# A change to a kernel

A Trainium2 kernel in raw Bass. Each change is traced through the code before it is run; then its result is given, and at the end why.

## The inputs

From the reference program:

~~~python
kernel_name = 'mk_vit_tower_cls_d2_tok_img512_r4_6244b1'
~~~

The reference program's inputs, by name, type and shape:

~~~text
x: float32 [32, 3, 64, 64]
cls_tok: float32 [1, 1, 128]
L0_tok_W: float32 [128, 768]
L0_tok_b: float32 [128]
L0_attn_wq: complex64 [8, 16, 16]
L0_attn_wk: complex64 [8, 16, 16]
L0_attn_wv: complex64 [8, 16, 16]
L0_attn_w1: complex64 [128, 128]
L0_attn_w2: complex64 [128, 128]
L0_attn_gn_scale: float32 [128]
L0_attn_gn_bias: float32 [128]
L0_ffn_gate_w: float32 [8, 128]
L0_ffn_gate_b: float32 [8]
L0_ffn_sw1: float32 [2, 512, 128]
L0_ffn_sb1: float32 [2, 512]
L0_ffn_sw2: float32 [2, 128, 512]
L0_ffn_sb2: float32 [2, 128]
L0_ffn_rw1: float32 [8, 512, 128]
L0_ffn_rb1: float32 [8, 512]
L0_ffn_rw2: float32 [8, 128, 512]
L0_ffn_rb2: float32 [8, 128]
L1_attn_w_qkv: float32 [128, 1536]
L1_attn_b_qkv: float32 [1536]
L1_attn_th1: float32 [8, 8]
L1_attn_th2: float32 [8, 8]
L1_attn_w_out: float32 [512, 128]
L1_attn_b_out: float32 [128]
L1_ffn_Wg: float32 [128, 32]
L1_ffn_W1: float32 [32, 128, 128]
L1_ffn_b1: float32 [32, 128]
L1_ffn_W2: float32 [32, 128, 128]
L1_ffn_b2: float32 [32, 128]
~~~

## The kernel

This version passes the check below. Parts that the changes do not touch are left out, as marked.

~~~python
from contextlib import ExitStack
import numpy as np
import concourse.bass as bass
from concourse import mybir
F32 = mybir.dt.float32
I32 = mybir.dt.int32
U32 = mybir.dt.uint32
F32R = mybir.dt.float32r
BF16 = mybir.dt.bfloat16
ALU = mybir.AluOpType
ACT = mybir.ActivationFunctionType
AX = mybir.AxisListType
B, S, D = 32, 17, 128
T = B * S
IMGS = 7
GT = IMGS * S
G = -(-T // GT)
KC = 6
H, E16 = 8, 16
EA, FF, FC = 10, 512, 4
NS = 2
ER = EA - NS
BS = 128
NB = (2 * T + ER * (BS - 1)) // BS
QUADS = NB // 4
REGION = 1024
REGION_BITS = 10
ROOMS = 64 * BS
RW = D + 4
SPARE = 16 * BS
RING = 3
WRING = 8
NX = 8
STEPS = 4
# ... lines 35 to 42 left out
HALF = T // 2
GRPS = 8
PER = B // GRPS
Q = 32
TP = T + Q - S
BATCH = 2
BATCHES = GRPS // BATCH
A_BANKS = (2, 3, 6, 7)
DOTS_BANK = (0, 1, 0, 1)
OUT_BANK = (0, 3, 0, 3, 0)
FOLD_BANK = (0, 3)
EM = 32
CAP = int(np.ceil(1.25 * 2 * T / EM))
PAIRS = EM // 2
ROOM = 64
TAKEN = 48
WHOLE = 112
WHOLE_LAST = 64
STRIDE = 1024
PIECES = ((0, 2), (2, 8), (8, PAIRS))
# ... lines 63 to 68 stand in the diff
VG_BANKS = (5, 6, 7, 5, 6)
EPS = 1e-5
def rows(g):
    return min(GT, T - g * GT)
def cols(g):
    return slice(g * GT, g * GT + rows(g))
def build(nc, dram, out):
    with ExitStack() as ctx:
        def sb(name, shape, dt=F32):
            return ctx.enter_context(nc.sbuf_tensor(name, shape, dt))
        def sb_in(scope, name, shape, dt=F32):
            return scope.enter_context(nc.sbuf_tensor(name, shape, dt))
        def sem(name):
            return ctx.enter_context(nc.semaphore(name))
        ps = ctx.enter_context(nc.psum_tensor("ps", [128, 8, 512], F32))
        ident = sb("ident", [128, 128])
        gate_w = sb("gate_w", [128, ER])
        gate_b = sb("gate_b", [1, ER])
        iota = sb("iota", [GT, EM])
        route_c = sb("route_c", [GT, STEPS + ER * ER + NX])
# ... lines 89 to 92 left out
        sb2_all = sb("sb2_all", [GT, NS, D])
        pair_ids = sb("pair_ids", [GT, 2 * G], I32)
        spare_row = sb("spare_row", [128, NB], U32)
# ... lines 96 to 99 left out
        b1_cols = sb("b1_cols", [128, NS * FC])
# ... lines 101 to 111 left out
        before = sb("before", [GT, GT], BF16)
# ... lines 113 to 141 left out
        place_of = sb("place_of", [GT, 2, EM])
        slot_rank = sb("slot_rank", [GT, G, 2])
        first_slot = sb("first_slot", [GT, G, 2])
        own_slot = sb("own_slot", [GT, G, 2])
        slot = sb("slot", [GT, G, 2], U32)
        gap = sb("gap", [GT, G, 2])
        gap_sum = sb("gap_sum", [GT, G])
        pair_w2 = sb("pair_w2", [GT, G, 2])
        carried = sb("carried", [GT, G])
# ... lines 151 to 156 stand in the diff
        with ExitStack() as experts0:
            w1_s = sb_in(experts0, "w1_s", [128, NS, FF])
            w2_s = sb_in(experts0, "w2_s", [128, NS, FC, D])
            w_ring = sb_in(experts0, "w_ring", [128, WRING, WIDE])
        m1 = sb("m1", [128, EM, D])
        m2 = sb("m2", [128, EM, D])
        o2_tok = sb("o2_tok", [GT, G, 2, D])
        ymoe = sb("ymoe", [GT, G, D])
        moe_b2 = sb("moe_b2", [128, PAIRS, D])
        xb2 = sb("xb2", [128, PAIRS, RW])
        with ExitStack() as retention:
# ... lines 168 to 173 left out
            w_ret_out = sb_in(retention, "w_ret_out", [128, D])
# ... lines 175 to 179 left out
            centre_w = sb_in(retention, "centre_w", [128, D // 2])
# ... lines 181 to 204 left out
            m_x = sb_in(hidden0, "m_x", [128, H, D])
            w_f = sb_in(hidden0, "w_f", [128, H, D])
        with ExitStack() as attention1:
            keysT = sb_in(attention1, "keysT", [128, H, T])
            heldT = sb_in(attention1, "heldT", [128, H, T])
            xq = sb_in(attention1, "xq", [128, GRPS, D])
            sm_e = sb_in(attention1, "sm_e", [128, GRPS, H, S])
            probsT = sb_in(attention1, "probsT", [128, GRPS, H, Q])
# ... lines 213 to 223 stand in the diff
        loaded, landed = {}, {}
        for names in together:
            shared_sem = sem("ld_" + names[0])
            for n in names:
                loaded[n], landed[n] = shared_sem, 16 * len(names)
        for n in small:
            if n not in loaded:
                loaded[n], landed[n] = sem("ld_" + n), 16
# ... lines 232 to 236 left out
        dve_step = sem("dve_step")
# ... lines 238 to 327 left out
        gap_ready = sem("gap_ready")
        gap_exp = sem("gap_exp")
        scattered2 = sem("scattered2")
        x2_loaded = [sem(f"x2_loaded{p}") for p in range(len(PIECES))]
        x2_turned = sem("x2_turned")
        x2T_ready = sem("x2T_ready")
        up2_done = sem("up2_done")
        hid2_ready = sem("hid2_ready")
        down2_done = sem("down2_done")
# ... lines 337 to 342 stand in the diff
        result_ready = sem("result_ready")
        stored = sem("stored")
        rooms = nc.dram_tensor("rooms", (ROOMS, RW), F32).ap()
        rooms2 = nc.dram_tensor("rooms2", (EM * STRIDE, RW), F32).ap()
        x_rows = nc.dram_tensor("x_rows", (TP, D), F32).ap()
        o_rows = nc.dram_tensor("o_rows", (SPARE + 2 * T, D), F32).ap()
        thresholds = route_c[:, 0:STEPS]
        below = route_c[:, STEPS:STEPS + ER * ER].rearrange("p (a b) -> p a b", a=ER)
        block_step = route_c[:, STEPS + ER * ER:]
# ... lines 352 to 354 left out
        def pair_rows():
            return o_rows[SPARE:, :].rearrange("(t k) d -> t (k d)", k=2)
# ... lines 357 to 369 left out
        def here(eng, *names):
            for n in names:
                eng.wait_ge(loaded[n], landed[n])
# ... lines 373 to 375 left out
        def _(sp):
            def load(name, dst, src):
                sp.dma_start(dst, src).then_inc(loaded[name], 16)
            for c in range(KC):
                sp.dma_start(patchesT[:, c, :], dram["patchesT"][:, c, :]).then_inc(patches_loaded[c], 16)
            load("ident", ident[:], dram["ident"])
            load("w_proj", w_proj[:], dram["w_proj"])
            load("w_vg", w_vg[:], dram["w_vg"])
            load("decay", decay[:], dram["decay"])
            load("centre_w", centre_w[:], dram["centre_w"])
            load("w_ret_out", w_ret_out[:], dram["w_ret_out"])
            for name, tile in (("gate_w", gate_w), ("gate_b", gate_b), ("iota", iota), ("route_c", route_c),
                               ("b1_cols", b1_cols),
                               ("pair_ids", pair_ids), ("spare_row", spare_row)):
                load(name, tile[:], dram[name])
            load("sb2_all", sb2_all[:].rearrange("p e d -> p (e d)"), dram["sb2_all"].partition_broadcast(GT))
            sp.dma_start(w1_s[:], dram["w1_s"]).then_inc(shared_loaded, 16)
            sp.wait_ge(zeroed, 1)
            for at, n in [(e * REGION, 5) for e in range(ER)] + [((ER - 1) * REGION + 5 * BS, 3)]:
                sp.dma_start(rooms[at:at + n * BS, :].rearrange("(p r) d -> p (r d)", p=BS),
                             zeros[:, 0:n * RW]).then_inc(rooms_zero, 16)
            sp.dma_start(w2_s[:], dram["w2_s"]).then_inc(shared_loaded, 16)
            load("b2_all", b2_all[:].rearrange("p e d -> p (e d)"), dram["b2_all"].partition_broadcast(128))
            load("w_t", w_t[:], dram["w_t"])
            load("w_out", w_out[:], dram["w_out"])
            load("th1_q", th1_q[:], dram["th1_q"])
            load("th2_v", th2_v[:], dram["th2_v"])
            load("b_out", b_out[:], dram["b_out"].partition_broadcast(GT))
            load("router_w", router_w[:], dram["router_w"])
            load("moe_b1", moe_b1[:], dram["moe_b1"])
            sp.dma_start(rooms2.rearrange("(e r) d -> e r d", e=EM)[:, 0:TAKEN, :].rearrange("e r d -> e (r d)").rearrange(
                "e (a c) -> e a c", a=12), zeros[0:EM, 0:TAKEN * RW // 12].unsqueeze(1).to_broadcast([EM, 12, TAKEN * RW // 12])
                         ).then_inc(rooms2_zero, 16)
            sp.dma_start(x_rows[T:TP, :], zeros[0:TP - T, 0:D]).then_inc(x_stored, 16)
            for b in range(ER):
                sp.dma_start(w_ring[:, b, :], dram["w_routed"][:, b, :]).then_inc(w_landed[b], 16)
            sp.wait_ge(scattered, 16 * 2 * G)
            for b in range(ER):
                sp.dma_start(xb[:, b, :], rooms[b * REGION:b * REGION + BS, :]).then_inc(xb_loaded[b], 16)
            sp.wait_ge(tables_ready, 2)
            for b in range(ER, NB):
                at = sp.value_load(room_at[0:1, b - ER:b - ER + 1], min_val=0, max_val=ROOMS - BS)
                own = nc.s_assert_within(at >> REGION_BITS, 0, ER - 1,
                                         skip_runtime_bounds_check_because="rows start below ER * REGION")
                sp.wait_ge(block_down, b - WRING + 1)
                sp.dma_start(xb[:, b, :], rooms[bass.ds(at, BS), :]).then_inc(xb_loaded[b - ER], 16)
                sp.dma_start(w_ring[:, b % WRING, :], dram["w_routed"][:, bass.ds(own, 1), :].rearrange(
                    "p a f -> p (a f)")).then_inc(w_landed[b % WRING], 16)
            sp.wait_ge(o_scattered, 16 * NB)
            for g in range(G):
                load_main(sp, o_tok, o_loaded[g], g)
            for g in range(G):
                sp.wait_ge(xn_ready, 2 * G + g + 1)
                sp.dma_start(x_rows[g * GT:g * GT + rows(g), :], xn[0:rows(g), g, :]).then_inc(x_stored, 16)
# ... lines 430 to 435 stand in the diff
                sp.dma_start(moe_b2[ROOM * half:ROOM * half + ROOM].rearrange("p j d -> p (j d)"),
                             dram["moe_b2"][half].partition_broadcast(ROOM)).then_inc(moe_b2_loaded, 16)
            expert_rows = rooms2.rearrange("(j two r) d -> two r j d", two=2, r=STRIDE)
            sp.wait_ge(xb2_zero, 1)
            sp.wait_ge(scattered2, 16 * 2 * G)
            for p, (first, past_) in enumerate(PIECES):
# ... lines 442 to 448 stand in the diff
            for g in (0, 2):
                sp.wait_ge(result_ready, g + 1)
                sp.dma_start(out[g * GT:g * GT + rows(g), :], ymoe[0:rows(g), g, :]).then_inc(stored, 16)
            sp.wait_ge(result_ready, G)
            sp.dma_start(out[LAST * GT:LAST * GT + WHOLE_LAST, :], ymoe[0:WHOLE_LAST, LAST, :]).then_inc(stored, 16)
            sp.wait_ge(stored, 16 * (G + 1))
        @blk.gpsimd
        def _(pool):
            def load(name, dst, src):
                pool.dma_start(dst, src).then_inc(loaded[name], 16)
# ... lines 459 to 472 left out
            load("embed_rows", embed_rows[:], dram["embed_rows"])
            load("embed_ind", embed_ind[:], dram["embed_ind"])
            load("parity", parity[:], dram["parity"])
# ... lines 476 to 482 left out
            load("gn_scale", gn_scale[:], dram["gn_scale"].partition_broadcast(GT))
            load("gn_bias", gn_bias[:], dram["gn_bias"].partition_broadcast(GT))
            load("before", before[:], dram["before"])
            load("ones", ones[:], dram["ones"])
            load("room_base", room_base[:], dram["room_base"])
            pool.wait_ge(zeroed, 1)
            rstd(0)
            def gates(g):
                n = rows(g)
                pool.wait_ge(silu_ready, g + 1)
                nc.gpsimd.tensor_tensor(gate_s[0:n, g, :], gate[0:n, g, :], gn_scale[0:n, :],
                                        ALU.mult).then_inc(gates_ready, 1)
                nc.gpsimd.tensor_tensor(gate_o[0:n, g, :], gate[0:n, g, :], gn_bias[0:n, :],
                                        ALU.mult).then_inc(gates_ready, 1)
# ... lines 497 to 513 left out
            here(pool, "gn_scale", "gn_bias")
# ... lines 515 to 517 left out
            here(pool, "pair_ids")
            nc.gpsimd.tensor_copy(xm[:, :, :, D:D + 1].bitcast(I32).rearrange("p g k a -> p (g k) a"),
                                  pair_ids[:].unsqueeze(2)).then_inc(ids_ready, 1)
# ... lines 521 to 536 left out
                        rooms2[:], bass.IndirectOffsetOnAxis(ap=slot[0:n, g, k:k + 1], axis=0),
                        xm[0:n, g, k, :], None).then_inc(scattered2, 16)
            def spread_rows2(j):
                past_ = ROOM + TAKEN
                pool.wait_ge(o2_ready, j + 1)
                nc.gpsimd.indirect_dma_start(
                    o_rows[:], bass.IndirectOffsetOnAxis(ap=result_row2[0:past_, j:j + 1], axis=0),
                    o2_sb[0:past_, j, :], None).then_inc(o2_scattered, 16)
            pool.wait_ge(rooms2_zero, 16)
# ... lines 546 to 552 stand in the diff
            def turn_out(layer, groups=range(G)):
                for g in groups:
                    act.wait_ge(xn_turned, layer * G + g + 1)
                    nc.scalar.copy(xT[:, cols(g)], ps[:, TURN_BANK[layer] + g % 2, 0:rows(g)]).then_inc(xT_ready, 1)
            for c in range(KC):
                act.dma_start(patch_w[:, c, :], dram["patch_w"][:, c, :]).then_inc(patches_loaded[c], 16)
            act.wait_ge(embed_done, 1)
            nc.scalar.copy(embed_tile[:], ps[0:GT, 5, 0:D]).then_inc(rows_out, 1)
            here(act, "w_proj")
# ... lines 562 to 586 left out
            def head_root(g):
                n = rows(g)
                act.wait_ge(gn_inv_ready, g + 1)
                own = slice(g * H, (g + 1) * H)
                nc.scalar.activation(gn_rstd[0:n, own], gn_inv[0:n, own], ACT.Sqrt).then_inc(grstd_ready, 1)
# ... lines 592 to 639 left out
            def first_hidden(u, ups):
                act.wait_ge(up_done, ups)
                at = 256 * (u % 2)
                nc.scalar.activation(hid_s[:, u // FC, u % FC, 0:FRONT], ps[:, FIRST_BANK[u], at:at + FRONT],
                                     ACT.Gelu, bias=b1_cols[:, u:u + 1]).then_inc(hid_ready, 1)
            def rest_hidden(u, ups):
                act.wait_ge(up_done, ups)
                nc.scalar.activation(hid_s[:, u // FC, u % FC, FRONT:T], ps[:, u % 4, 0:T - FRONT],
                                     ACT.Gelu, bias=b1_cols[:, u:u + 1]).then_inc(hid_ready, 1)
# ... lines 649 to 685 left out
            def exponents(b):
                act.wait_ge(dots_read, b + 1)
                own = sm_e[:, BATCH * b:BATCH * b + BATCH]
                nc.scalar.activation(own, own, ACT.Exp).then_inc(sme_ready, 1)
# ... lines 690 to 747 left out
            nc.scalar.activation(gap[:], gap[:], ACT.Exp).then_inc(gap_exp, 1)
            here(act, "moe_b1")
            def rectified(j):
                act.wait_ge(up2_done, j + 1)
                for half in range(2):
                    e = 2 * j + half
                    at = 2 * ROOM * half + ROOM * half
                    nc.scalar.activation(hid2[:, e, :], ps[:, 2 + j % 2, at:at + ROOM],
# ... lines 756 to 762 stand in the diff
            for g in (1, 3):
                act.wait_ge(result_ready, g + 1)
                act.dma_start(out[g * GT:g * GT + rows(g), :], ymoe[0:rows(g), g, :]).then_inc(stored, 16)
            act.wait_ge(result_ready, G)
            act.dma_start(out[LAST * GT + WHOLE_LAST:T, :], ymoe[WHOLE_LAST:rows(LAST), LAST, :]).then_inc(stored, 16)
        @blk.vector
        def _(dve):
            steps = [0]
            def step(ins):
                steps[0] += 1
                ins.then_inc(dve_step, 1)
                dve.wait_ge(dve_step, steps[0])
# ... lines 775 to 780 left out
            def variance(nth, g):
                dve.wait_ge(aggr_ready, nth * G + g + 1)
                nc.vector.tensor_scalar(ln_var[:, g:g + 1], mv[:, g, 1:2], EPS, None,
                                        ALU.add).then_inc(var_ready, 1)
            def normalise(nth, g):
                width = D if nth == 0 else D - 1
                dve.wait_ge(rstd_ready, g + 1 if nth == 0 else 2 * G - BY_ROOT + g + 1)
                nc.vector.tensor_scalar(xn[:, g, 0:width], h[:, g, 0:width], mv[:, g, 0:1], ln_rstd[:, g:g + 1],
                                        ALU.subtract, ALU.mult).then_inc(xn_ready, 1)
# ... lines 790 to 798 left out
            def embedded(g):
                dve.wait_ge(embed_done, g + 2)
                dve.wait_ge(rows_out, 1)
                return nc.vector.tensor_tensor(h[0:rows(g), g, :], ps[0:rows(g), g, 0:D], embed_tile[0:rows(g), :], ALU.add)
            layernorm(0, embedded)
            here(dve, "decay", "parity")
            dve.wait_ge(xT_ready, G)
            for s_ in range(2):
                nc.vector.tensor_scalar(kT[:, s_, :], xT[:, 0:T], parity[:, s_:s_ + 1], None, ALU.mult).then_inc(x_masked, 1)
            dve.wait_ge(proj_done, 2)
            nc.vector.tensor_copy(halves(qT0[:, 1, :]), ps[:, 2:4, 0:HALF]).then_inc(q_out, 1)
            def decayed(g):
# ... lines 811 to 813 left out
                for r in range(4):
                    dve.wait_ge(s_done, 4 * g + r + 1)
                    src = ps[0:n, r, 0:4 * GT].rearrange("p (j a n) -> p j a n", j=2, a=2)[:, :, :, 0:n]
                    nc.vector.tensor_tensor(sd[0:n, g % 2, r, :, :, 0:n], src,
                                            decay[0:n, r, :, 0:n].unsqueeze(2).to_broadcast([n, 2, 2, n]),
                                            ALU.mult).then_inc(s_out, 1)
            def heads(ap):
                return ap.rearrange("p (h e) -> p h e", h=H)
            def head_var(g):
                n = rows(g)
                own = slice(g * H, (g + 1) * H)
                dve.wait_ge(sq_ready, g + 1)
                nc.vector.tensor_reduce(gn_var[0:n, own], sq[0:n, g % 2], AX.X, ALU.add).then_inc(gvar_ready, 1)
                dve.wait_ge(gates_ready, 2 * g + 2)
                nc.vector.tensor_tensor(z[0:n, g, :], ps[0:n, 5, 0:D], gate_s[0:n, g, :],
                                        ALU.mult).then_inc(yc_gated, 1)
                dve.wait_ge(gvar_ready, g + 1)
                nc.vector.reciprocal(gn_inv[0:n, own], gn_var[0:n, own]).then_inc(gn_inv_ready, 1)
            def scale_heads(g):
# ... lines 833 to 835 left out
                nc.vector.tensor_tensor(heads(z[0:n, g, :]), heads(z[0:n, g, :]),
                                        gn_rstd[0:n, g * H:(g + 1) * H].unsqueeze(2).to_broadcast([n, H, E16]),
                                        ALU.mult).then_inc(z_scaled, 1)
            def retained(g):
                n = rows(g)
                dve.wait_ge(ret_done, g + 1)
                nc.vector.tensor_tensor(h[0:n, g, :], ps[0:n, 7, 0:D], h[0:n, g, :], ALU.add).then_inc(h_joined, 1)
# ... lines 843 to 845 left out
            def normalised(g, nth=1):
# ... lines 847 to 850 left out
                nc.vector.tensor_scalar(xm[0:n, g, 0, 0:D], h[0:n, g, :], mv[0:n, g, 0:1], ln_rstd[0:n, g:g + 1],
                                        ALU.subtract, ALU.mult).then_inc(xn_ready, 1)
            def pick(g):
                n = rows(g)
                dve.wait_ge(logits_done, g + 1)
                own = ps[0:n, 2 + g % 2, 0:ER]
                step(nc.vector.max(top8[0:n, g, :], own))
                nc.vector.max_index(top_i[0:n, g, :], top8[0:n, g, :], own).then_inc(picks_ready, 1)
            def mark(g, count):
                n = rows(g)
                own = slice(g, g + count)
                shape = [n, count, 2, ER]
                dve.wait_ge(picks_ready, g + count)
                nc.vector.tensor_tensor(first2[0:n, own], iota[0:n, 0:ER].unsqueeze(1).unsqueeze(1).to_broadcast(shape),
                                        top_i[0:n, own, 0:2].unsqueeze(3).to_broadcast(shape),
                                        ALU.is_equal).then_inc(pick_marked, count)
                dve.wait_ge(pick_marked, g + count)
                nc.vector.tensor_tensor(either[0:n, own], first2[0:n, own, 0, :], first2[0:n, own, 1, :],
                                        ALU.add).then_inc(first2_ready, count)
            def place(g, count):
# ... lines 871 to 875 left out
                with nc.allow_low_precision(reason="whole numbers below 2**24"):
                    nc.vector.tensor_reduce(room[0:n, g:g + count, :].rearrange("p g k -> p (g k)"), room_of[0:n, 0:2 * count],
                                            AX.X, ALU.add).then_inc(room_ready, count)
# ... lines 879 to 945 left out
            with nc.allow_low_precision(reason="whole numbers below 2**24"):
                nc.vector.tensor_reduce(block_of[:], past[:], AX.X, ALU.add).then_inc(tables_ready, 1)
            step(nc.vector.tensor_tensor(room_sum[:], room_sum[:], block_step[0:1], ALU.add))
            nc.vector.tensor_scalar(room_at[:], room_sum[:], float(ROOMS - BS), None, ALU.min).then_inc(tables_ready, 1)
            nc.vector.tensor_tensor(top_e[:], top8[:], top8[:, :, 0:1].to_broadcast([GT, G, 8]),
                                    ALU.subtract).then_inc(top_shifted, 1)
# ... lines 952 to 955 left out
            def shared_joined(g):
                n = rows(g)
                dve.wait_ge(shared_done, g + 1)
                nc.vector.tensor_tensor(h[0:n, g, :], ps[0:n, SHARED_BANKS[g], 0:D], h[0:n, g, :],
                                        ALU.add).then_inc(shared_added, 1)
            def block_biased(b):
                if b < ER:
                    bias = b2_all[:, b, :]
                else:
                    own = dve.value_load(block_of[0:1, b - ER:b - ER + 1], min_val=0, max_val=ER - 1)
                    bias = b2_all[:, bass.ds(own, 1), :].rearrange("p a d -> p (a d)")
                dve.wait_ge(block_down, b + 1)
                nc.vector.tensor_tensor(o_sb[:, b, :], ps[:, 4 + b % 2, 0:D], bias, ALU.add).then_inc(block_out, 1)
            here(dve, "w_t", "th1_q", "th2_v", "w_out")
            nc.vector.tensor_tensor(w_t[:, :, 0:D - 1], w_t[:, :, 0:D - 1], w_t[:, :, D - 1:D].to_broadcast([128, 12, D - 1]),
                                    ALU.subtract).then_inc(w_centred, 1)
# ... lines 972 to 983 left out
            def score_weights(c):
                nc.vector.tensor_tensor(q_mixed[:, c], w_t[:, c, 0:D].unsqueeze(1).to_broadcast([128, H, D]),
                                        th1_q[:, c, :].unsqueeze(2).to_broadcast([128, H, D]),
                                        ALU.mult).then_inc(q_mixed_ready, 1)
            def out_weights(c):
                nc.vector.tensor_tensor(out_mixed[:, c], w_out[:, c, :].unsqueeze(1).to_broadcast([128, H, D]),
                                        th2_v[:, c, :].unsqueeze(2).to_broadcast([128, H, D]),
                                        ALU.mult).then_inc(out_mixed_ready, 1)
# ... lines 992 to 1004 left out
            def experts_joined(g):
# ... lines 1006 to 1009 left out
                nc.vector.scalar_tensor_tensor(h[0:n, g, :], o_tok[0:n, g, 0, :], pair_w[0:n, g, 0:1], h[0:n, g, :],
                                               ALU.mult, ALU.add).then_inc(first_added, 1)
            def pair_joined(g):
                n = rows(g)
                dve.wait_ge(first_added, g + 1)
                nc.vector.scalar_tensor_tensor(h[0:n, g, :], o_tok[0:n, g, 1, :], pair_w[0:n, g, 1:2],
                                               h[0:n, g, :], ALU.mult, ALU.add).then_inc(h_joined, 1)
# ... lines 1017 to 1033 left out
            def shifted(b):
                own = slice(BATCH * b, BATCH * b + BATCH)
# ... lines 1036 to 1039 left out
                nc.vector.tensor_tensor(sm_e[:, own], dots, sm_max[:, own].unsqueeze(3).to_broadcast(shape),
                                        ALU.subtract).then_inc(dots_read, 1)
            def softmaxed(b):
                own = slice(BATCH * b, BATCH * b + BATCH)
# ... lines 1044 to 1047 left out
                nc.vector.tensor_tensor(probs[:, own, :, 0:S], sm_e[:, own], sm_sum[:, own].unsqueeze(3).to_broadcast(shape),
                                        ALU.mult).then_inc(probs_ready, 1)
                dve.wait_ge(probs_ready, b + 1)
                nc.vector.transpose(probsT[:, own].rearrange("p s h q -> p (s h q)"),
                                    probs[:, own].rearrange("p s h q -> p (s h q)")).then_inc(probsT_ready, 1)
            def attended(g):
                n = rows(g)
                dve.wait_ge(proj1_done, g + 1)
                nc.vector.tensor_tensor(h[0:n, g, :], ps[0:n, OUT_BANK[g], 0:D], h[0:n, g, :],
                                        ALU.add).then_inc(h_joined, 1)
                stats(3, g)
            def normalised3(g):
# ... lines 1060 to 1062 left out
                else:
                    dve.wait_ge(std_ready, BY_ROOT + g - BY_POW + 1)
                    step(nc.vector.reciprocal(ln_rstd[:, g:g + 1], ln_std[:, g:g + 1]))
                nc.vector.tensor_scalar(xm[0:n, g, 0, 0:D], h[0:n, g, :], mv[0:n, g, 0:1], ln_rstd[0:n, g:g + 1],
                                        ALU.subtract, ALU.mult).then_inc(xn_ready, 1)
            def pick2(g):
                n = rows(g)
                dve.wait_ge(logits_done, G + g + 1)
                own = ps[0:n, ROUTER_BANK[g], GT:GT + EM]
                step(nc.vector.max(top8[0:n, g, :], own))
                nc.vector.max_index(top_i[0:n, g, :], top8[0:n, g, :], own).then_inc(picks_ready, 1)
            def mark2(g):
# ... lines 1075 to 1077 left out
                nc.vector.tensor_tensor(marks2[0:n, g], iota[0:n].unsqueeze(1).to_broadcast(shape),
                                        top_i[0:n, g, 0:2].unsqueeze(2).to_broadcast(shape),
                                        ALU.is_equal).then_inc(pick_marked, 1)
            def place2(g):
                n = rows(g)
                dve.wait_ge(rank2_done, g + 1)
                step(nc.vector.tensor_tensor(place_of[0:n], marks2[0:n, g],
                                             ps[0:n, ROUTER_BANK[g], GT + EM:GT + 2 * EM].unsqueeze(1).to_broadcast([n, 2, EM]),
                                             ALU.mult))
                with nc.allow_low_precision(reason="whole numbers below 2**24"):
                    nc.vector.tensor_reduce(slot[0:n, g, :], place_of[0:n], AX.X, ALU.add).then_inc(slot_ready, 1)
# ... lines 1089 to 1129 left out
            nc.vector.tensor_scalar(own_slot[:], slot[:], 1.0, None, ALU.mult)
            step(nc.vector.tensor_scalar(first_slot[:], top_i[:, :, 0:2], float(STRIDE), None, ALU.mult))
            step(nc.vector.tensor_tensor(slot_rank[:], own_slot[:], first_slot[:], ALU.subtract))
            nc.vector.tensor_tensor(gap[:], top8[:, :, 0:2], top8[:, :, 0:1].to_broadcast([GT, G, 2]),
                                    ALU.subtract).then_inc(gap_ready, 1)
            dve.wait_ge(gap_exp, 1)
            pair_shape = [GT, G, 2]
            step(nc.vector.tensor_reduce(gap_sum[:], gap[:], AX.X, ALU.add))
            step(nc.vector.reciprocal(gap_sum[:], gap_sum[:]))
            step(nc.vector.tensor_tensor(pair_w2[:], gap[:], gap_sum[:].unsqueeze(2).to_broadcast(pair_shape), ALU.mult))
            step(nc.vector.scalar_tensor_tensor(pair_w2[:], slot_rank[:], float(CAP), pair_w2[:], ALU.is_lt, ALU.mult))
# ... lines 1141 to 1147 stand in the diff
                                                      h[0:n, g, :], ALU.mult, ALU.add)
            step(last)
            dve.wait_ge(moe_b2_loaded, 32)
            def slots_in(j):
# ... lines 1152 to 1165 stand in the diff
            slots_in(2)
            for j in range(1, PAIRS):
# ... lines 1168 to 1178 stand in the diff
                n = rows(g)
# ... lines 1180 to 1186 stand in the diff
            def mm(out_, lhsT, rhs, first=True, last=True):
                return nc.tensor.matmul(out_, lhsT, rhs, start=first, stop=last)
            def turn(ready, base, src, turned, evacuated, after=False, bank=5, banks=2, groups=range(G), between=None,
                     fill_bank=None):
                for g in groups:
                    n = rows(g)
                    pe.wait_ge(ready, base[g])
                    if g >= banks or after:
# ... lines 1195 to 1204 left out
            def fill(count, bank):
                for _ in range(count):
                    mm(ps[:, bank, :], filler[:, 0:128], filler[:])
            pe.wait_ge(filler_ready, 1)
            fill(6, 7)
            for c in range(KC):
                if c == KC // 2:
                    here(pe, "embed_ind", "embed_rows")
                    mm(ps[0:GT, 5, 0:D], embed_ind[:], embed_rows[:]).then_inc(embed_done, 1)
                pe.wait_ge(patches_loaded[c], 32)
                for g in range(G):
                    last = mm(ps[0:rows(g), g, 0:D], patchesT[:, c, cols(g)], patch_w[:, c, :], c == 0, c == KC - 1)
                    if c == KC - 1:
                        last.then_inc(embed_done, 1)
            here(pe, "w_proj")
            mm(ps[:, 7, 0:128], w_proj[:, 2, :], w_proj[:, 0, :], True, False)
            pe.wait_ge(proj_negated, 1)
            mm(ps[:, 7, 0:128], w_neg[:], w_proj[:, 1, :], False, True).then_inc(score_done, 1)
            mm(ps[:, 7, 128:256], w_proj[:, 2, :], w_proj[:, 1, :], True, False)
            mm(ps[:, 7, 128:256], w_proj[:, 3, :], w_proj[:, 0, :], False, True).then_inc(score_done, 1)
            fill(3, 6)
            here(pe, "ident")
# ... lines 1227 to 1229 left out
            for u in range(2):
                for a in range(2):
                    last = mm(ps[:, 2 * u + a, 0:HALF], w_score[:, u, :], xT[:, a * HALF:(a + 1) * HALF])
                last.then_inc(proj_done, 1)
            here(pe, "w_vg")
            def values_gates(g):
                if g >= 3:
                    pe.wait_ge(silu_ready, g - 2)
                mm(ps[0:rows(g), VG_BANKS[g], 0:3 * D], xT[:, cols(g)], w_vg[:]).then_inc(vg_done, 1)
            def scores(g):
                n = rows(g)
                for r in range(4):
                    own = slice(32 * r, 32 * r + 32)
                    if g >= 1:
                        pe.wait_ge(s_out, 4 * (g - 1) + r + 1)
                    for j in range(2):
                        dst = ps[0:n, r, 0:4 * GT].rearrange("p (j a n) -> p j a n", j=2, a=2)[:, j, :, 0:n]
                        last = mm(dst, kT[own, j, cols(g)], qT0[own, :, cols(g)])
                    last.then_inc(s_done, 1)
            def retain(g):
# ... lines 1250 to 1254 left out
                for j in range(2):
                    for a in range(2):
                        for r in range(4):
                            at = a * D + (2 * r + j) * E16
                            last = mm(ps[32 * r:32 * r + 32, 4, j * GT:j * GT + n],
                                      vg[0:n, g, at:at + 32], sd[0:n, g % 2, r, j, a, 0:n], a == 0, a == 1)
                last.then_inc(y_done, 1)
            def centre(g):
                n = rows(g)
                pe.wait_ge(yT_out, g + 1)
                if g == 0:
                    here(pe, "centre_w")
# ... lines 1267 to 1269 left out
                for j in range(2):
                    last = mm(ps[0:n, 5, 0:D].rearrange("p (r j e) -> p j r e", j=2, e=E16)[:, j], yT_raw[:, g % 2, j, 0:n], centre_w[:])
                last.then_inc(yc_done, 1)
            def turn_z(g):
# ... lines 1274 to 1281 left out
                mm(ps[0:D, 6, 0:n], z[0:n, g, :], ident[0:n, 0:n], False, True).then_inc(z_turned, 1)
# ... lines 1283 to 1290 left out
            def retention_out(g):
# ... lines 1292 to 1297 left out
                mm(ps[0:n, 7, 0:D], zT[:, cols(g)], w_ret_out[:]).then_inc(ret_done, 1)
            def first_logits(g):
# ... lines 1300 to 1304 left out
                mm(dst, xT[:, cols(g)], gate_w[:], False, True).then_inc(logits_done, 1)
            def rooms_of(g, count):
# ... lines 1307 to 1311 left out
                for own in range(g, g + count):
# ... lines 1313 to 1316 left out
                    last = mm(dst, before[0:n, 0:n], either[0:n, own, :], False, True)
                last.then_inc(room_done, count)
            def counts():
                pe.wait_ge(hid_ready, 6)
                for f in range(G):
                    n = rows(f)
                    last = mm(ps[0:GT, 5, 0:ER], ones[0:n, :], either[0:n, f, :], f == 0, f == G - 1)
                last.then_inc(counts_done, 1)
# ... lines 1325 to 1348 left out
            def shared_down(g):
# ... lines 1350 to 1358 left out
                for e in range(NS):
                    for c in range(FC):
                        last = mm(dst, hid_s[:, e, c, cols(g)], w2_s[:, e, c, :], e == 0 and c == 0,
                                  e == NS - 1 and c == FC - 1)
                last.then_inc(shared_done, 1)
# ... lines 1364 to 1438 left out
            def block_ups(b):
# ... lines 1440 to 1443 left out
                for c in range(FC):
                    last = mm(ps[:, b % 2, c * BS:(c + 1) * BS],
                              w_ring[:, b % WRING, c * 128:(c + 1) * 128],
                              xbT[:, b, :])
                last.then_inc(block_up, 1)
            def block_downs(b):
# ... lines 1450 to 1454 left out
                for c in range(FC):
                    last = mm(ps[:, 4 + b % 2, 0:D], hid_b[:, b % RING, c, :],
                              w_ring[:, b % WRING, FF + FC + c * D:FF + FC + (c + 1) * D], c == 0, c == FC - 1)
                last.then_inc(block_down, 1)
# ... lines 1459 to 1469 left out
            def mixed(half):
                if half == 0:
                    pe.wait_ge(q_mixed_ready, 4)
                for c in range(4):
                    last = mm(ps[:, half, :], w_t[:, 4 + c, 0:D],
                              q_mixed[:, c, 4 * half:4 * half + 4, :].rearrange("p g d -> p (g d)"), c == 0, c == 3)
                last.then_inc(m_done, 1)
            def folded(half, steps=range(4)):
# ... lines 1478 to 1480 left out
                for c in steps:
                    last = mm(ps[:, FOLD_BANK[half], :], w_t[:, 8 + c, 0:D],
                              out_mixed[:, c, 4 * half:4 * half + 4, :].rearrange("p g d -> p (g d)"), c == 0, c == 3)
                if 3 in steps:
                    last.then_inc(wf_done, 1)
# ... lines 1486 to 1496 left out
            def dots(b):
                if b >= 2:
                    pe.wait_ge(dots_read, b - 1)
                for s_ in range(BATCH):
                    for i in range(PER):
                        at = S * (PER * (BATCH * b + s_) + i)
                        last = mm(ps[Q * i:Q * i + Q, DOTS_BANK[b], s_ * H * S:(s_ + 1) * H * S].rearrange(
                            "p (h m) -> p h m", h=H), xT[:, at:at + Q], keysT[:, :, at:at + S])
                last.then_inc(dots_done, 1)
            def held(b):
# ... lines 1507 to 1509 left out
                for s_ in range(BATCH):
                    grp = BATCH * b + s_
                    for i in range(PER):
                        last = mm(ps[:, 4 + i, s_ * H * S:(s_ + 1) * H * S].rearrange("p (h q) -> p h q", h=H),
                                  xq[Q * i:Q * i + Q, grp, :], probsT[Q * i:Q * i + Q, grp, :, 0:S])
                last.then_inc(held_done, 1)
            def project(g, heads=range(H)):
# ... lines 1517 to 1520 left out
                for hh in heads:
                    last = mm(ps[0:n, OUT_BANK[g], 0:D], heldT[:, hh, cols(g)], w_f[:, hh, :], hh == 0, hh == H - 1)
                if H - 1 in heads:
                    last.then_inc(proj1_done, 1)
# ... lines 1525 to 1530 left out
            def router_logits(g):
# ... lines 1532 to 1534 left out
                mm(ps[0:rows(g), ROUTER_BANK[g], GT:GT + EM], xT[:, cols(g)], router_w[:]).then_inc(logits_done, 1)
            def slot_ranks(g):
# ... lines 1537 to 1544 left out
                for k in range(2):
                    last = mm(dst, before[0:n, 0:n], marks2[0:n, g, k, :], False, k == 1)
                last.then_inc(rank2_done, 1)
# ... lines 1548 to 1606 left out
            here(pe, "m1", "m2")
            pe.wait_ge(h_joined, 4 * G)
            fill(FILLS, 6)
            def pair_turned(j):
                for p, (first, past_) in enumerate(PIECES):
                    if j == first:
# ... lines 1613 to 1616 left out
            def pair_up(j):
# ... lines 1618 to 1620 left out
                for half in range(2):
                    last = mm(ps[:, 2 + j % 2, 2 * ROOM * half:2 * ROOM * (half + 1)], m1[:, 2 * j + half, :], x2T[:, j, :])
                last.then_inc(up2_done, 1)
            def pair_down(j):
                pe.wait_ge(hid2_ready, 2 * (j + 1))
                if j >= 2:
                    pe.wait_ge(o2_ready, j - 1)
                for half in range(2):
                    last = mm(ps[ROOM * half:ROOM * (half + 1), 4 + j % 2, 0:D], hid2[:, 2 * j + half, :], m2[:, 2 * j + half, :])
                last.then_inc(down2_done, 1)
# ... lines 1631 to 1633 left out
            pair_up(1)
            pair_down(0)
            pair_turned(2)
            pair_turned(3)
            pair_down(1)
            pair_up(2)
            for j in range(2, PAIRS):
                if j + 2 < PAIRS:
                    pair_turned(j + 2)
# ... lines 1643 to 1648 stand in the diff
    x = i["x"].reshape(B, 3, 4, 16, 4, 16).transpose(1, 3, 5, 0, 2, 4).reshape(3 * 256, B, 16)
    xp = np.zeros((3 * 256, B, S), f)
    xp[:, :, 1:] = x
    a["patchesT"] = xp.reshape(KC, 128, T).transpose(1, 0, 2)
    a["patch_w"] = i["L0_tok_W"].T.reshape(KC, 128, D).transpose(1, 0, 2)
    a["embed_rows"] = np.stack([i["L0_tok_b"], i["cls_tok"].reshape(D)])
    is_cls = (np.arange(GT) % S == 0)
    a["embed_ind"] = np.stack([~is_cls, is_cls]).astype(f)
    a["ident"] = np.eye(128, dtype=f)
    def parts(w):
        return w.view(f).reshape(*w.shape, 2)
    wq, wk, wv = (parts(i["L0_attn_" + n]) for n in ("wq", "wk", "wv"))
    proj = np.zeros((128, 2, 2, H, E16), f)
    vgw = np.zeros((128, 3, H, E16), f)
# ... lines 1663 to 1668 left out
    vgw[:, 2] = parts(i["L0_attn_w1"])[:, :, 0].reshape(128, H, E16)
    a["w_proj"] = proj.reshape(128, 4, 128)
    a["w_vg"] = vgw.reshape(128, 3 * D)
    a["w_ret_out"] = parts(i["L0_attn_w2"])[:, :, 0]
    odd = np.arange(128) // E16 % 2
    a["parity"] = np.stack([odd == 0, odd == 1], axis=1).astype(f)
    a["gn_scale"], a["gn_bias"] = i["L0_attn_gn_scale"], i["L0_attn_gn_bias"]
    gammas = (1.0 - np.exp(np.linspace(np.log(1.0 / 512.0), np.log(1.0 / 32.0), H))).astype(f)
    at = np.arange(GT)
    same = at[:, None] // S == at[None, :] // S
    late = at[None, :] - at[:, None]
    dec = [np.where(same & (late >= 0), g.astype(np.float64) ** np.maximum(late, 0), 0.0) for g in gammas]
    a["decay"] = np.stack(dec).astype(f).reshape(4, 2, GT, GT).transpose(2, 0, 1, 3)
    centre = np.zeros((4, 2, E16, 4, E16), f)
    for r in range(4):
        centre[r, 0, :, r] = np.eye(E16, dtype=f) - f(1.0 / E16)
    a["centre_w"] = centre.reshape(128, D // 2)
    a["gate_w"] = i["L0_ffn_gate_w"].T
    a["gate_b"] = i["L0_ffn_gate_b"][None]
    less = np.arange(ER)[None, :] < np.arange(ER)[:, None]
    a["route_c"] = np.broadcast_to(np.concatenate(
        [BS * np.arange(1, STEPS + 1), less.reshape(-1), BS * np.arange(1, NX + 1)]).astype(f), (GT, STEPS + ER * ER + NX))
    a["room_base"] = np.concatenate([REGION * np.arange(ER), STRIDE * np.arange(EM)]).astype(f)[None]
    a["pair_ids"] = np.ascontiguousarray(
# ... lines 1693 to 1698 stand in the diff
    a["b1_cols"] = i["L0_ffn_sb1"].reshape(NS * FC, 128).T
    a["w_routed"] = np.concatenate(
        [i["L0_ffn_rw1"].transpose(2, 0, 1), i["L0_ffn_rb1"].reshape(ER, FC, 128).transpose(2, 0, 1),
         i["L0_ffn_rw2"].reshape(ER, D, FC, 128).transpose(3, 0, 2, 1).reshape(128, ER, FC * D)], axis=2)
    a["b2_all"] = i["L0_ffn_rb2"].reshape(ER * D)
    a["sb2_all"] = i["L0_ffn_sb2"].reshape(-1)
    w_all = np.concatenate([i["L1_attn_w_qkv"], i["L1_attn_b_qkv"][None]], axis=0)
    a["w_t"] = w_all.T.reshape(12, 128, D + 1).transpose(1, 0, 2)
    own_head = 2 * np.arange(4)[None, :] + np.arange(128)[:, None] // DH
    a["th1_q"] = i["L1_attn_th1"].T[own_head]
    a["th2_v"] = i["L1_attn_th2"][own_head]
    a["w_out"] = i["L1_attn_w_out"].reshape(4, 128, D).transpose(1, 0, 2)
    a["b_out"] = i["L1_attn_b_out"]
    a["router_w"] = i["L1_ffn_Wg"]
    a["before"] = (at[:, None] < at[None, :]).astype(f)
    a["ones"] = np.ones((GT, GT), f)
    a["m1"] = i["L1_ffn_W1"].transpose(1, 0, 2)
    a["m2"] = i["L1_ffn_W2"].transpose(1, 0, 2)
    a["moe_b1"] = i["L1_ffn_b1"].T
    a["moe_b2"] = i["L1_ffn_b2"].reshape(PAIRS, 2, D).transpose(1, 0, 2).reshape(2, PAIRS * D)
    return {k: np.ascontiguousarray(v) for k, v in a.items()}
def kernel(**inputs):
    import concourse.bacc as bacc
    from concourse.bass_utils import run_bass_kernel_spmd
    arrays = lay_out({k: np.ascontiguousarray(v) for k, v in inputs.items()})
    nc = bacc.Bacc("TRN2", target_bir_lowering=False, num_devices=1)
    dram = {k: nc.dram_tensor("in_" + k, v.shape, mybir.dt.from_np(v.dtype), kind="ExternalInput").ap()
            for k, v in arrays.items()}
    out = nc.dram_tensor("out_h", (T, D), F32, kind="ExternalOutput").ap()
    build(nc, dram, out)
    r = run_bass_kernel_spmd(nc, [{"in_" + k: v for k, v in arrays.items()}], core_ids=[0])
    return r.results[0]["out_h"].reshape(B, S, D)
~~~

## The check

Each version is built for the chip and then run in the instruction-level simulator with its race detector on. The run must end, and the outputs must be finite and agree with the reference within bounds. A version can fail by a data race, a semaphore race, a deadlock, NaN or inf, wrong values, a read of memory that it has not written, or a refusal by the build. The simulator fills memory that was never written with NaN and refuses most reads of bytes that still belong to an earlier tile. The race detector takes semaphore waits and drains, with what follows from them, as order. Queue order serves between TensorE's matmuls and transposes, except in the row-tile case below; on another engine it does not order a compute instruction's write after an earlier compute instruction's read, whatever the distance. It also counts as data races, when nothing orders them, two engines on one PSUM bank and 32-partition quadrant, reads included; two matmuls from different row tiles of one tiling mode into one bank and quadrant; and two Pool instructions in which different Q7 cores both read or both write the same 16 partitions, the cores being counted from each operand's start partition. A wait on an engine's compute instruction covers its earlier compute instructions. Most reads of SBUF or PSUM bytes last written under another tensor's name are refused, padding included.

## Change 1, to the kernel above

~~~diff
--- before.py
+++ after.py
@@ -63,6 +63,10 @@
 LAST = G - 1
 BY_POW = 2
 FILLS = 38
+OWN = 3
+SENT = PAIRS - OWN
+OWN_BANK = (6, 7, 6, 7, 0)
+OWN_COL = (0, 0, 256, 256, 256)
 ROUTER_BANK = (1, 2, 1, 2, 1)
 TURN_BANK = (5, 0, 4, 0)
 FILL_BANK = (0, None, None, None)
@@ -151,6 +155,10 @@
         fallback = sb("fallback", [GT, G])
         kept = sb("kept", [GT, G])
         result_row2 = sb("result_row2", [128, PAIRS], U32)
+        own_c = sb("own_c", [128, GT + 2 * G])
+        own_id = sb("own_id", [128, OWN])
+        own_at = sb("own_at", [128, 2 * G, OWN])
+        sent_w = sb("sent_w", [GT, G, 2])
         sm_max = sb("sm_max", [128, GRPS, H])
         sm_sum = sb("sm_sum", [128, GRPS, H])
         probs = sb("probs", [128, GRPS, H, Q])
@@ -213,11 +221,12 @@
         x2T = sb("x2T", [128, PAIRS, 2 * ROOM])
         hid2 = sb("hid2", [128, EM, ROOM])
         o2_sb = sb("o2_sb", [128, PAIRS, D])
+        own = sb("own", [128, 2 * G, OWN, GT])
         small = ["embed_ind", "embed_rows", "ident", "w_proj", "w_vg", "w_ret_out",
                  "gn_scale", "gn_bias", "parity", "decay", "centre_w", "gate_w", "gate_b", "iota", "b1_cols", "b2_all", "sb2_all", "route_c", "room_base", "pair_ids", "spare_row",
                  "w_t", "th1_q", "th2_v", "w_out", "b_out", "router_w", "before", "ones", "moe_b1",
-                 "m1", "m2"]
-        together = (("m1", "m2"), ("w_ret_out", "centre_w", "gate_w", "gate_b", "iota", "route_c", "b1_cols", "sb2_all", "pair_ids", "spare_row"),
+                 "m1", "m2", "own_c"]
+        together = (("m1", "m2", "own_c"), ("w_ret_out", "centre_w", "gate_w", "gate_b", "iota", "route_c", "b1_cols", "sb2_all", "pair_ids", "spare_row"),
                     ("b2_all", "w_t", "w_out", "th1_q", "th2_v", "b_out", "router_w", "moe_b1"),
                     ("before", "ones", "room_base"),
                     ("embed_rows", "embed_ind"), ("gn_scale", "gn_bias"))
@@ -337,6 +346,7 @@
         moe_b2_loaded = sem("moe_b2_loaded")
         xb2_zero = sem("xb2_zero")
         o2_ready = sem("o2_ready")
+        own_marked = sem("own_marked")
         o2_scattered = sem("o2_scattered")
         o2_loaded = [sem(f"o2_loaded{g}") for g in range(G)]
         first_paired = sem("first_paired")
@@ -430,6 +440,7 @@
             sp.wait_ge(x_stored, 16 * (G + 1))
             for i in range(PER):
                 sp.dma_start(xq[Q * i:Q * i + Q, :, :], image_rows(i)).then_inc(xq_loaded, 16)
+            load("own_c", own_c[:], dram["own_c"])
             load("m1", m1[:], dram["m1"])
             load("m2", m2[:], dram["m2"])
             for half in range(2):
@@ -442,7 +453,7 @@
                 for half in range(2):
                     sp.dma_start(xb2[ROOM * half:ROOM * half + TAKEN, first:past_, :],
                                  expert_rows[half, 0:TAKEN, first:past_, :]).then_inc(x2_loaded[p], 16)
-            sp.wait_ge(o2_scattered, 16 * PAIRS)
+            sp.wait_ge(o2_scattered, 16 * SENT)
             load_main(sp, o2_tok, o2_loaded[0], 0)
             load_main(sp, o2_tok, o2_loaded[2], 2)
             load_main(sp, o2_tok, o2_loaded[4], 4)
@@ -546,7 +557,7 @@
             rstd(3, range(0, BY_POW))
             for g in range(G):
                 scatter2(g)
-            for j in range(PAIRS):
+            for j in range(SENT):
                 spread_rows2(j)
         @blk.scalar
         def _(act):
@@ -756,7 +767,7 @@
                                          ACT.Relu, bias=moe_b1[:, e:e + 1]).then_inc(hid2_ready, 1)
             for j in range(PAIRS):
                 rectified(j)
-            act.wait_ge(o2_scattered, 16 * PAIRS)
+            act.wait_ge(o2_scattered, 16 * SENT)
             load_rest(act, o2_tok, o2_rest_loaded)
             load_main(act, o2_tok, o2_loaded[1], 1)
             load_main(act, o2_tok, o2_loaded[3], 3)
@@ -1141,7 +1152,8 @@
             step(nc.vector.tensor_reduce(carried[:], pair_w2[:], AX.X, ALU.add))
             nc.vector.tensor_scalar(fallback[:], carried[:], 1e-12, None, ALU.is_le)
             step(nc.vector.tensor_scalar(kept[:], carried[:], 1e-12, None, ALU.is_gt))
-            nc.vector.tensor_tensor(pair_w2[:], pair_w2[:], kept[:].unsqueeze(2).to_broadcast(pair_shape), ALU.mult)
+            step(nc.vector.tensor_tensor(pair_w2[:], pair_w2[:], kept[:].unsqueeze(2).to_broadcast(pair_shape), ALU.mult))
+            nc.vector.scalar_tensor_tensor(sent_w[:], first_slot[:], float(2 * SENT * STRIDE), pair_w2[:], ALU.is_lt, ALU.mult)
             for g in range(G):
                 n = rows(g)
                 last = nc.vector.scalar_tensor_tensor(h[0:n, g, :], xm[0:n, g, 0, 0:D], fallback[0:n, g:g + 1],
@@ -1152,14 +1164,28 @@
                 for p, (first, past_) in enumerate(PIECES):
                     if j == first:
                         dve.wait_ge(x2_loaded[p], 32)
-                        nc.vector.tensor_tensor(
+                        step(nc.vector.tensor_tensor(
                             result_row2[:, first:past_], xb2[:, first:past_, D:D + 1].bitcast(U32).rearrange("p b a -> p (b a)"),
-                            spare_row[:, first:past_], ALU.max)
+                            spare_row[:, first:past_], ALU.max))
                 dve.wait_ge(x2_turned, j + 1)
                 nc.vector.tensor_copy(x2T[:, j, :], ps[:, j % 2, 0:2 * ROOM]).then_inc(x2T_ready, 1)
             def pair_biased(j):
                 dve.wait_ge(down2_done, j + 1)
                 nc.vector.tensor_tensor(o2_sb[:, j, :], ps[:, 4 + j % 2, 0:D], moe_b2[:, j, :], ALU.add).then_inc(o2_ready, 1)
+            def own_tokens():
+                step(nc.vector.tensor_scalar(own_id[:], result_row2[:, SENT:PAIRS], 1.0, None, ALU.mult))
+                step(nc.vector.tensor_tensor(own_at[:], own_id[:].unsqueeze(1).to_broadcast([128, 2 * G, OWN]),
+                                             own_c[:, GT:GT + 2 * G].unsqueeze(2).to_broadcast([128, 2 * G, OWN]), ALU.subtract))
+            def own_mark(gk):
+                nc.vector.tensor_tensor(own[:, gk], own_c[:, 0:GT].unsqueeze(1).to_broadcast([128, OWN, GT]),
+                                        own_at[:, gk].unsqueeze(2).to_broadcast([128, OWN, GT]), ALU.is_equal).then_inc(own_marked, 1)
+            def own_added(g):
+                n = rows(g)
+                dve.wait_ge(down2_done, PAIRS + g + 1)
+                for k in range(2):
+                    at_ = OWN_COL[g] + D * k
+                    step(nc.vector.scalar_tensor_tensor(h[0:n, g, :], ps[0:n, OWN_BANK[g], at_:at_ + D], pair_w2[0:n, g, k:k + 1],
+                                                        h[0:n, g, :], ALU.mult, ALU.add))
             slots_in(0)
             slots_in(1)
             pair_biased(0)
@@ -1168,11 +1194,19 @@
                 if j + 2 < PAIRS:
                     slots_in(j + 2)
                 pair_biased(j)
+                if j == 6:
+                    here(dve, "own_c")
+                    own_tokens()
+                if 6 < j < PAIRS:
+                    own_mark(j - 7)
+            own_mark(2 * G - 1)
+            for g in range(G):
+                own_added(g)
             def first_pair(g):
                 n = rows(g)
                 dve.wait_ge(o2_loaded[g], 16)
                 dve.wait_ge(o2_rest_loaded, 32)
-                nc.vector.scalar_tensor_tensor(h[0:n, g, :], o2_tok[0:n, g, 0, :], pair_w2[0:n, g, 0:1], h[0:n, g, :],
+                nc.vector.scalar_tensor_tensor(h[0:n, g, :], o2_tok[0:n, g, 0, :], sent_w[0:n, g, 0:1], h[0:n, g, :],
                                                ALU.mult, ALU.add).then_inc(first_paired, 1)
             first_pair(0)
             for g in range(G):
@@ -1180,7 +1214,7 @@
                 if g + 1 < G:
                     first_pair(g + 1)
                 dve.wait_ge(first_paired, g + 1)
-                nc.vector.scalar_tensor_tensor(ymoe[0:n, g, :], o2_tok[0:n, g, 1, :], pair_w2[0:n, g, 1:2], h[0:n, g, :],
+                nc.vector.scalar_tensor_tensor(ymoe[0:n, g, :], o2_tok[0:n, g, 1, :], sent_w[0:n, g, 1:2], h[0:n, g, :],
                                                ALU.mult, ALU.add).then_inc(result_ready, 1)
         @blk.tensor
         def _(pe):
@@ -1643,6 +1677,17 @@
                 if j + 1 < PAIRS:
                     pair_up(j + 1)
                 pair_down(j)
+            def own_sum(g):
+                n = rows(g)
+                pe.wait_ge(own_marked, 2 * (g + 1))
+                for k in range(2):
+                    at_ = OWN_COL[g] + D * k
+                    for o in range(OWN):
+                        last = mm(ps[0:n, OWN_BANK[g], at_:at_ + D], own[:, 2 * g + k, o, 0:n], o2_sb[:, SENT + o, :], o == 0, o == OWN - 1)
+                last.then_inc(down2_done, 1)
+            pe.wait_ge(o2_ready, PAIRS)
+            for g in range(G):
+                own_sum(g)
 def lay_out(i):
     f = np.float32
     a = {}
@@ -1693,6 +1738,8 @@
         (SPARE + np.arange(2)[None, None, :] + 2 * (GT * np.arange(G)[None, :, None] + at[:, None, None])).astype(np.int32).reshape(
             GT, 2 * G))
     a["spare_row"] = (np.arange(128)[:, None] + BS * np.arange(NB)[None]).astype(np.uint32)
+    starts = SPARE + np.arange(2)[None, :] + 2 * GT * np.arange(G)[:, None]
+    a["own_c"] = np.broadcast_to(np.concatenate([2 * np.arange(GT), starts.reshape(-1)]).astype(f), (128, GT + 2 * G))
     a["iota"] = np.broadcast_to(np.arange(EM, dtype=f), (GT, EM))
     a["w1_s"] = i["L0_ffn_sw1"].transpose(2, 0, 1)
     a["w2_s"] = i["L0_ffn_sw2"].reshape(NS, D, FC, 128).transpose(3, 0, 2, 1)
~~~

### Trace

1. The diff, hunk by hunk.
   - Constants: OWN = 3, SENT = 13, OWN_BANK = (6, 7, 6, 7, 0), OWN_COL = (0, 0, 256, 256, 256).
   - New SBUF: `own_c` [128,129], `own_id`, `own_at`, `sent_w`; later `own` [128,10,3,119].
   - `own_c` joins the load group of `m1`, `m2`; new semaphore `own_marked`; a load on the sync queue.
   - Waits on `o2_scattered` fall to 16*13 on sync and scalar; Pool spreads 13 pairs.
   - VectorE: two added `step`s, `sent_w`, `own_tokens`, `own_mark`, `own_added`; the final pairs use `sent_w`.
   - TensorE: `own_sum` per group into banks 6, 7, 6, 7, 0, incrementing `down2_done`.
   - `lay_out`: array `own_c`.

2. Sizes: T = 544, GT = 119, G = 5, `rows(4)` = 68, PAIRS = 16, NB = 16, SPARE = 2048. `own_c` has 119 + 10 = 129 columns in both places. The load group holds three names, so `landed` is 48, and the three loads raise it to 48. `here(pe, "m1", "m2")` and `here(dve, "own_c")` both wait for the full count. No partial count is used.

3. Could `own` overlie live bytes? The tensors of `attention1` take 17408 + 17408 + 4096 + 4352 + 8192 = 51456 bytes. The printed late tensors take 3 × 8192 + 14280 = 38856, so `own` falls over `heldT` and `xq` if the allocator stacks them. `project` and `held` read those on TensorE before `proj1_done`, and `attended` waits `proj1_done` for each group before any `own_mark`. Each `own_mark` writes the whole [128,3,119] slice under the name `own`, before the matmul reads it. This closes; the complete space total cannot be formed from the printed lines.

4. Are the fewer scatters consistent? Pool issues j = 0..12, each adding 16, giving 208; both waits ask for 16*13 = 208. Rows of experts 26..31 are not rewritten in `o_rows`, so `o2_tok` holds older data there. The first layer scattered into those rows, and sync waited `16 * NB` before loading them. The weight is `sent_w` = (`first_slot` < 26*1024) * `pair_w2`, which is zero exactly for experts 26 and above. Finite data times zero contributes nothing.

5. Is `sent_w` ordered? `first_slot` was written by a stepped instruction, and the `pair_w2` multiplication is now stepped. `sent_w` itself has no increment, but `step(last)` after the h loop covers earlier VectorE instructions. `first_pair` comes much later. Closed.

6. Are ids ready? At j = 6, `slots_in(8)` runs first; 8 is the start of the piece (8, 16), so `result_row2[:, 8:16]` is written with a step. `own_tokens` then reads columns 13..15, and its two instructions are stepped. Loop trips: j = 7 gives `own_mark(0)`, j = 11 gives `own_mark(4)`, j = 15 gives `own_mark(8)`; after the loop comes `own_mark(9)`. That is 10 increments, and `own_sum(4)` waits for 10.

7. Is the mask right? An id is 2048 + k + 2*(119g + t). Subtracting the start 2048 + k + 238g leaves 2t, compared with 2*arange(119). A different k gives an odd number, and a different g shifts by 238, past the maximum 236. Spare ids lie below 2048 and give negatives, so unused slots match nothing. Rows 48..63 have zero ids and so become spare. `o2_sb` is written on all 128 partitions by `pair_biased`. Values close.

8. Do waits deadlock? TensorE waits `o2_ready` for 16, given by `pair_biased(15)`, which waits `down2_done` 16 from `pair_down(15)`. Then `own_sum(g)` raises `down2_done` to 17..21, and `own_added(g)` waits 16 + g + 1. All marks precede `own_added` on VectorE, so no cycle. The increments come from one engine in order.

9. Accumulation in PSUM: within a bank, k = 0 finishes its three matmuls before k = 1 starts. The Trainium skill's PSUM page says a starting matmul clears bits over the bank, not data. So completed sums stay, including group 0's when group 2 starts in bank 6.

10. Bank traffic against earlier users: `slots_in` reads of bank 0 precede `o2_ready` = 16 on VectorE, so group 4's write in bank 0 is after them. `pair_biased` reads banks 4 and 5, and `rectified` reads 2 and 3; neither meets OWN_BANK.

11. Question: what separates `own_added(0)` from `own_sum(2)`? `own_sum(0)` writes `ps[0:119, 6, 0:256]` and raises `down2_done` to 17. VectorE then issues two stepped reads of `ps[0:119, 6, 0:128]` and `[128:256]`. Meanwhile TensorE goes on: `own_sum(1)` writes bank 7 at 0:256, and `own_sum(2)` writes `ps[0:119, 6, 256:512]`. Its only wait is `pe.wait_ge(own_marked, 6)`. All ten increments of `own_marked` come from instructions placed before `own_added(0)`, so that wait says nothing about its reads. The `step` increments go to `dve_step`, on which `own_sum` does not wait.

12. Disjoint columns do not help: each bank is 512 fp32, so columns 0:256 and 256:512 of index 6 are one bank, and partitions 0:119 share all four quadrants. The skill's PSUM page says a TensorE write and a VectorE read on one bank and quadrant collide even at disjoint columns, and asks for guards by bank and quadrant. The check counts the same.

13. The same holds for `own_sum(3)` against `own_added(1)` in bank 7. Group 4 in bank 0 has no such partner.

14. Weighing: masks, weights, counts and loads close. The unordered pair is TensorE writing bank 6 for group 2 while VectorE may read bank 6 for group 0, with no wait between them on any schedule; bank 7 repeats it. The forecast is a data race reported as a PSUM bank conflict.

Verdict before the run: it fails with a data race (chance of passing: 5 in 100).

### Result

The version failed with a data race.

~~~text
PsumBankConflict: PSUM bank conflict (core 0): DVE READ(ps) and the earlier PE WRITE(ps) both use PSUM bank 6, partitions 0-31, and nothing orders them: the earlier instruction is PE instruction #785 and engine DVE is only synchronized with PE instructions through #775.
Prior Instruction I-3161 :  PE Matmult out=[dt.float32@ps_set+3456:[[4096, 119], [1, 128]]] in=[dt.float32@o2_sb_set+1664:[[2048, 128], [1, 128]], dt.float32@own_set+1785:[[3570, 128], [1, 119]]] start_tensor_calc=True stop_tensor_calc=False tile_size=(128, 128) tile_position=(0, 0) 
Current Instruction I-1901 : DVE TensorScalarPtr wait:S[down2_done]>=17 out=[dt.float32@h_set:[[640, 119], [1, 128]]] in=[dt.float32@ps_set+3072:[[4096, 119], [1, 128]], dt.float32@pair_w2_set:[[10, 119], [1, 1]], dt.float32@h_set:[[640, 119], [1, 128]]] op0=AluOpType.mult reverse0=False op1=AluOpType.add reverse1=False apply_transpose=False is_tensor_scalar_addr=False is_scalar_tensor_tensor=True is_tensor_tensor_scan=False negate_second_output=False  update:S[dve_step]++1
~~~

## Trying a fix

Step 11 found it. PE #785, writing `ps_set+3456` from `own_set+1785`, is `own_sum(2)` at k = 1, o = 0; DVE I-1901, reading `ps_set+3072` after `down2_done` >= 17, is `own_added(0)`, synchronized only through #775, the end of `own_sum(0)`. Step 13's bank 7 pair is mended too.

~~~diff
--- before.py
+++ after.py
@@ -66,5 +66,5 @@
 OWN = 3
 SENT = PAIRS - OWN
-OWN_BANK = (6, 7, 6, 7, 0)
+OWN_BANK = (6, 7, 1, 5, 0)
 OWN_COL = (0, 0, 256, 256, 256)
 ROUTER_BANK = (1, 2, 1, 2, 1)
~~~

Every group now has its own bank, so no later `own_sum` meets an `own_added` read. Banks 1 and 5 were last read by `slots_in(15)` and `pair_biased(15)` on VectorE, both covered by `pe.wait_ge(o2_ready, PAIRS)`. Columns 256:512 fit a bank; counts and space are unchanged. The remaining risk is a second fault behind the first, such as `own` placed over bytes whose users are not printed. Chance of passing: 88 in 100.

The patched version passed the check.

The run confirms that one bank per group ends the reported conflict in bank 6 and leaves none in bank 7, which the message did not reach; the patched version was not run on a chip. The patch cures the fault without a new wait, so the overlap of `own_sum` with `own_added` stays. It gives up only the sharing: five banks instead of three. The forecast's worry about bytes under `own` did not come true in the simulator.

## Why change 1 failed

The rule comes from the check and from the Trainium skill's PSUM page: two engines on one bank and 32-partition quadrant must be ordered, even at disjoint columns.

Before the change, `pair_down` kept it in banks 4 and 5 with `pe.wait_ge(o2_ready, j - 1)`, a wait for the bank's previous reader. `own_sum` has no such wait.

On a chip it would go wrong whenever the two overlap: that page says the collision raises an error and colliding reads mostly return wrong data.

The trace in hindsight. The forecast was right. Steps 11 and 12 decided it, and both hold.

Step 4's "exactly" is too strong: `sent_w` is also zero wherever `pair_w2` is, as for a `slot_rank` of `CAP` or more. Its argument needs only the zeros for experts 26 and above, so it stands.

Step 3 leans on left-out call lines for the order of `attended` before the marks, step 4 on the left-out scatters of the first layer, and step 7 on the left-out zeroing of `xb2`.

Step 13's second pair, in bank 7, is gone from the patched version, where groups 1 and 3 use banks 7 and 5. That version passes with the masks, weights, counts and waits of steps 2 to 8 unchanged, which settles those doubts for the simulator.

To carry over. When matmul groups reuse a PSUM bank and 32-partition quadrant, at whatever columns, look for a wait, or what follows from one, that orders the new writes and the other engine's accesses for the earlier group. A wait on the matmul's own inputs gives that order only where the increment it counts comes after those accesses.
